# A change to a kernel

A Trainium2 kernel in Tile. Each change is traced through the code before it is run; then its result is given, and at the end why.

## The inputs

From the reference program:

~~~python
kernel_name = 'mk_adaln_ffn_d1_seqx_r2_178a76'
~~~

The reference program's inputs, by name, type and shape:

~~~text
x: float32 [2, 2048, 512]
cond_1024: float32 [2, 512]
L0_cond_weight: float32 [512, 512]
L0_ffn_gate_w: float32 [2, 512]
L0_ffn_w1: float32 [2, 512, 2048]
L0_ffn_b1: float32 [2, 2048]
L0_ffn_w2: float32 [2, 2048, 512]
L0_ffn_b2: float32 [2, 512]
L0_ffn_sw1: float32 [512, 2048]
L0_ffn_sb1: float32 [2048]
L0_ffn_sw2: float32 [2048, 512]
L0_ffn_sb2: float32 [512]
~~~

## The kernel

This version passes the check below. Parts that the changes do not touch are left out, as marked.

~~~python
import math
from contextlib import ExitStack
import concourse.bass as bass
import concourse.tile as tile
from concourse import mybir
from concourse.bass import ts
from concourse._compat import with_exitstack
F32 = mybir.dt.float32
I32 = mybir.dt.int32
AF = mybir.ActivationFunctionType
ALU = mybir.AluOpType
@with_exitstack
def kernel_body(
    ctx: ExitStack,
    tc: tile.TileContext,
    xT: bass.AP,
    x: bass.AP,
    condT: bass.AP,
    cw: bass.AP,
    gate: bass.AP,
    w1: bass.AP,
    w2: bass.AP,
# ... lines 23 to 27 left out
):
    nc = tc.nc
    P = 128
    D, N = xT.shape
    B = condT.shape[2]
    E = gate.shape[0]
    H = sw1.shape[1]
    assert E == 2
    KD = D // P
    K2 = KD // 2
    T = 512
    NT = N // T
    TPB = NT // B
    NB = N // P
    HC = H // P
    H2 = HC // 2
    GC = 4
    NG = H // (GC * P)
    U = 2 * T
    NU = N // U
    NLARGE = NU - 1
    MID = NLARGE * U
    MID2 = MID + T
    SMALL = MID2 + 2 * P
    NSMALL = 3
    L = SMALL + NSMALL * P
    NS = L // P
    SCALE = 1.0 / math.sqrt(D)
    EPS = 1e-8
    TIE = 2.0 ** -25
# ... lines 58 to 60 left out
    const = ctx.enter_context(tc.tile_pool(name="const", bufs=1))
    wpool = ctx.enter_context(tc.tile_pool(name="wpool", bufs=3))
    work = ctx.enter_context(tc.tile_pool(name="work", bufs=1))
    dram = ctx.enter_context(tc.tile_pool(name="dram", bufs=1, space=bass.MemoryType.DRAM))
    psum = ctx.enter_context(tc.tile_pool(name="psum", bufs=4, space=bass.MemoryType.PSUM))
    def bank(tag, name):
        return psum.tile([P, T], F32, tag=tag, name=name)
    def io(name, shape=None):
        return work.tile(shape or [P, D], F32, tag="io", name=name, bufs=4)
    zs_all = work.tile([P, 7, K2, T], F32, tag="zs", name="zs_all")
    B11, T1, T2, T4, B21, B22, B12 = range(7)
    def zslot(i, W=T):
        return zs_all[:, i].rearrange("p k w -> p (k w)")[:, : K2 * W].rearrange("p (k w) -> p k w", k=K2)
    zD = dram.tile([N + P, D], F32, name="zD")
    zTD = [dram.tile([P, KD, U], F32, name=f"zTD{u}") for u in range(NU)]
    accD = dram.tile([N + P, D], F32, name="accD")
    s1S = dram.tile([1, H2, P, 4, K2, P], F32, name="s1S")
    s2S = dram.tile([1, 4, P, H2, D // 2], F32, name="s2S")
    s1E = dram.tile([E, H2, P, 4, K2, P], F32, name="s1E")
    s2E = dram.tile([E, 4, P, H2, D // 2], F32, name="s2E")
    H4 = H2 // 2
    LV, MV = ("A11", "A12", "A22", "S1", "S2", "S3", "S4"), ("a11", "S2", "S3", "S1", "a22", "a12", "S4")
    w2S = dram.tile([1, 7, P, 7, H4, P], F32, name="w2S")
    w2E = dram.tile([E, 7, P, 7, H4, P], F32, name="w2E")
    zeroR = dram.tile([E, D], F32, name="zeroR")
    zeroC = dram.tile([E, P, KD], F32, name="zeroC")
    cond_sb = const.tile([P, KD, B], F32, name="cond_sb")
    nc.sync.dma_start(cond_sb, condT)
    cw_sb = wpool.tile([P, KD, D], F32, tag="w2", name="cw_sb")
# ... lines 90 to 92 left out
    def load_xT(u):
        xt[u] = work.tile([P, KD, U], F32, tag=f"h{u % 2}", name=f"xt{u}")
        for t in range(2):
            nc.sync.dma_start(xt[u][:, :, ts(t, T)], xT_v[:, :, u * U + t * T : u * U + (t + 1) * T])
    xt[0] = work.tile([P, KD, U], F32, tag="h0", name="xt0")
# ... lines 98 to 102 left out
    b1_sb = const.tile([P, E + 1, HC], F32, name="b1_sb")
    nc.scalar.dma_start(b1_sb, b1T.rearrange("e p c -> p e c"))
    gate_sb = wpool.tile([P, E, D], F32, tag="w1", name="gate_sb")
    nc.scalar.dma_start(gate_sb, gate.unsqueeze(0).to_broadcast([P, E, D]))
    b2_sb = wpool.tile([P, D], F32, tag="w1", name="b2_sb")
    nc.scalar.dma_start(b2_sb[: E + 1, :], b2)
    ident = const.tile([P, P], F32, name="ident")
# ... lines 110 to 114 left out
    before = const.tile([P, P], F32, name="before")
# ... lines 116 to 120 left out
    ones = const.tile([P, P], F32, name="ones")
# ... lines 122 to 126 left out
    tok_i = const.tile([P, NB], I32, name="tok_i")
    nc.gpsimd.iota(tok_i, pattern=[[P, NB]], base=0, channel_multiplier=1)
    tok_f = const.tile([P, NB], F32, name="tok_f")
    nc.vector.tensor_copy(tok_f, tok_i)
    col_i = const.tile([P, P], I32, name="col_i")
    nc.gpsimd.iota(col_i, pattern=[[1, P]], base=0, channel_multiplier=0)
    col_f = const.tile([P, P], F32, name="col_f")
    nc.vector.tensor_copy(col_f, col_i)
    pad_f = const.tile([P, 1], F32, name="pad_f")
    nc.vector.tensor_scalar(pad_f, tok_f[:, :1], float(N + 1), None, add)
    def sums(o, a11, a12, a21, a22):
        s1, s2, s3, s4 = o
        nc.vector.tensor_add(s1, a21, a22)
        nc.vector.tensor_sub(s2, s1, a11)
        nc.vector.tensor_sub(s3, a11, a21)
        nc.vector.tensor_sub(s4, a12, s2)
    ys = const.tile([P, KD, B], F32, name="ys")
    nc.vector.tensor_scalar_mul(ys, cond_sb, SCALE)
    cws = work.tile([P, B, KD, D], F32, tag="O", name="cws")
    def modulate(b):
        for k in range(KD):
            nc.vector.tensor_scalar_mul(cws[:, b, k, :], cw_sb[:, k, :], ys[:, k, b : b + 1])
    def halves(w):
        return [w[:, j * K2 : (j + 1) * K2, i * K2 * P : (i + 1) * K2 * P] for i in range(2) for j in range(2)]
    def sums0(b, tile):
        sums([tile[:, i] for i in range(4)], *halves(cws[:, b]))
        return tile
    modulate(0)
    cwS = {0: sums0(0, wpool.tile([P, 4, K2, K2 * P], F32, tag="w2", name="cwS0"))}
    ys2 = const.tile([P, KD, B], F32, name="ys2")
    nc.vector.tensor_mul(ys2, ys, ys)
    cw2 = wpool.tile([P, KD, D], F32, tag="w2", name="cw2")
    for k in range(KD):
        nc.scalar.activation(cw2[:, k, :], cw_sb[:, k, :], AF.Square)
    dd = const.tile([P, KD, B], F32, name="dd")
    bsum = const.tile([P, KD], F32, name="bsum")
    def modulation_parts():
        var = const.tile([P, KD, B], F32, name="var")
# ... lines 165 to 167 left out
        vr = work.tile([P, D], F32, tag="zrow", name="vr", bufs=2)
# ... lines 169 to 174 left out
        root = const.tile([P, KD, B], F32, name="root")
        nc.scalar.activation(root, var, AF.Sqrt)
        d0 = const.tile([P, KD, B], F32, name="d0")
        nc.vector.reciprocal(d0, root)
        nt = const.tile([P, KD, B], F32, name="nt")
# ... lines 180 to 185 left out
        for o in range(KD):
            nc.tensor.matmul(
                pb[:, o : o + 1], b2_sb[: E + 1, ts(o, P)], ones[: E + 1, :1], start=True, stop=True
            )
        nc.vector.tensor_copy(bsum, pb[:, :KD])
        yield
    modulation = modulation_parts()
    gdiff = work.tile([P, D], F32, tag="zrow", name="gdiff", bufs=2)
    def job1(e, c):
        r = work.tile([P, KD, 2, P], F32, tag="cr", name="r1", bufs=2)
        for i in range(2):
            nc.gpsimd.dma_start(
                r[:, :, i, :], w1[e][:, ts(c + i * H2, P)].rearrange("(k p) h -> p k h", p=P)
            )
        def make():
            o = work.tile([P, 4, K2, P], F32, tag="cs", name="o1", bufs=2)
            lo, hi = slice(0, K2), slice(K2, KD)
            sums([o[:, i] for i in range(4)], r[:, lo, 0], r[:, hi, 0], r[:, lo, 1], r[:, hi, 1])
            nc.gpsimd.dma_start(s1E[e, c], o)
        return make
    def job2(src, dst, c, eng):
        r = work.tile([P, 2, D], F32, tag="cr", name="r2", bufs=2)
        eng.dma_start(r, src.rearrange("(i c p) d -> c p i d", p=P, i=2)[c])
        def make():
            o = work.tile([P, 4, D // 2], F32, tag="cs", name="o2", bufs=2)
            lo, hi = slice(0, D // 2), slice(D // 2, D)
            sums([o[:, i] for i in range(4)], r[:, 0, lo], r[:, 1, lo], r[:, 0, hi], r[:, 1, hi])
            nc.gpsimd.dma_start(dst.rearrange("s p c d -> c p s d")[c], o)
        return make
    def split_twice(src, q, dst, tiles, stored=None, store=None, then=None):
        r, S, Y = tiles()
        nc.gpsimd.dma_start(r, src.rearrange("(j k q p) d -> q p (j k) d", p=P, q=H4, k=2)[q])
        if stored is not None:
            for k in range(2):
                nc.gpsimd.dma_start(S[:, :, k], stored.rearrange("s p (k q) d -> q k p s d", q=H4)[q, k])
        yield
        half = slice(0, D // 2), slice(D // 2, D)
        if stored is None:
            sums(
                [S[:, i] for i in range(4)],
                r[:, 0:2, half[0]], r[:, 2:4, half[0]], r[:, 0:2, half[1]], r[:, 2:4, half[1]],
            )
            for k in range(2):
                nc.gpsimd.dma_start(store.rearrange("s p (k q) d -> q k p s d", q=H4)[q, k], S[:, :, k])
            yield
        def group(l0, n, x, y):
            out = dst[l0 : l0 + n].rearrange("l p m q d -> q m p l d")[q]
            s2_, s3_, s1_, s4_ = (y[:, :, i] for i in range(4))
            sums((s1_, s2_, s3_, s4_), x(0, 0), x(1, 0), x(0, 1), x(1, 1))
            for i, m in enumerate(("S2", "S3", "S1", "S4")):
                nc.gpsimd.dma_start(out[MV.index(m)], y[:, :, i])
            for m, k, c in (("a11", 0, 0), ("a22", 1, 1), ("a12", 1, 0)):
                nc.gpsimd.dma_start(out[MV.index(m)], x(k, c))
        group(3, 4, lambda k, m: S[:, :, k, ts(m, P)], Y)
        yield
        y = work.tile([P, 2, 4, P], F32, tag="cs", name="yr", bufs=2)
        rj = r.rearrange("p (j k) d -> p j k d", k=2)
        group(0, 2, lambda k, m: rj[:, :, k, ts(m, P)], y)
        y2 = work.tile([P, 1, 4, P], F32, tag="cs", name="yr2", bufs=2)
        group(2, 1, lambda k, m: rj[:, 1:2, k, D // 2 + m * P : D // 2 + (m + 1) * P], y2)
        yield
        if then:
            then(r)
            yield
    part = {}
    rb1 = const.tile([P, E, HC], F32, name="rb1")
    nc.vector.tensor_scalar_max(rb1, b1_sb[:, :E, :], 0.0)
    zero_late = []
    def zeros_add(e, q, r):
        if q == 0:
            part[e] = work.tile([P, D], F32, tag="zrow", name=f"part{e}", bufs=2)
        for i in range(4):
            s = rb1[:, e, i * H4 + q : i * H4 + q + 1]
            if q == 0 and i == 0:
                nc.vector.tensor_scalar_mul(part[e], r[:, i, :], s)
            else:
                nc.vector.scalar_tensor_tensor(part[e], r[:, i, :], s, part[e], ALU.mult, add)
        if q == H4 - 1:
            zero_late.append(lambda: zeros_end(e))
    def zeros_end(e):
        pc = bank("pa", f"pcr{e}")
        nc.tensor.matmul(pc[:1, :D], ones[:, :1], part[e], start=True, stop=True)
        row = io(f"crow{e}")
        nc.vector.tensor_copy(row[:1, :], pc[:1, :D])
        nc.gpsimd.dma_start(zeroR[1 - e].unsqueeze(0), row[:1, :])
        pc = bank("pa", f"pcc{e}")
        for o in range(KD):
            nc.tensor.matmul(pc[:, o : o + 1], part[e][:, ts(o, P)], ones[:, :1], start=True, stop=True)
        col = const.tile([P, KD], F32, name=f"ccol{e}")
        nc.vector.tensor_copy(col, pc[:, :KD])
        nc.gpsimd.dma_start(zeroC[1 - e], col)
    class Jobs:
        def __init__(self, jobs):
            self.jobs, self.make = jobs, None
        def step(self):
            make, self.make = self.make, (self.jobs.pop(0)() if self.jobs else None)
            if make:
                make()
    shared_jobs = Jobs([lambda c=c: job2(sw2, s2S[0], c, nc.sync) for c in range(H2)])
    expert_jobs = Jobs([lambda e=e, c=c: job1(e, c) for e in range(E) for c in range(H2)])
    def job_tiles(r):
        def tiles():
            a = [wpool.tile([P, 4 * D], F32, tag="w2", name=f"job{i}") for i in range(3)]
            return (
                a[0].rearrange("p (i d) -> p i d", i=4),
                a[1].rearrange("p (s k d) -> p s k d", s=4, k=2),
                a[2].rearrange("p (l m d) -> p l m d", l=4, m=4),
            )
        return tiles
    def z_tiles():
        flat = zs_all.rearrange("p s k w -> p (s k w)")
        n = 4 * D
        at = [flat[:, (1 + 2 * i) * n // 2 : (3 + 2 * i) * n // 2] for i in range(3)]
        return (
            at[0].rearrange("p (i d) -> p i d", i=4),
            at[1].rearrange("p (s k d) -> p s k d", s=4, k=2),
            at[2].rearrange("p (l m d) -> p l m d", l=4, m=4),
        )
    def shared_split():
        for q in range(H4):
            yield from split_twice(sw2, q, w2S[0], z_tiles, stored=s2S[0])
    def expert_split():
        for e in range(E):
            for q in range(H4):
                yield from split_twice(
                    w2[e], q, w2E[e], job_tiles(q), store=s2E[e], then=lambda r: zeros_add(e, q, r)
                )
    shared_split, expert_split = shared_split(), expert_split()
    def split_step(which):
        for f in zero_late[:]:
            zero_late.remove(f)
            f()
        next(which, None)
    score = const.tile([P, NB], F32, name="score")
    mask = const.tile([P, NB], F32, name="mask")
    zt = {}
    def rows_of(u, j, tag="pa"):
        pt = bank(tag, f"pt{u}_{j}")
        for k in range(KD):
            nc.tensor.transpose(pt[:, ts(k, P)], zt[u][:, k, ts(j, P)], ident)
        zr = io(f"zr{u}_{j}")
        nc.scalar.copy(zr, pt)
        junk = work.tile([P, D], F32, tag="zp", name=f"junk{u}_{j}")
        c = u * (U // P) + j
        nc.vector.scalar_tensor_tensor(
            junk, zr, 1.0, gdiff, ALU.mult, ALU.mult, accum_out=score[:, c : c + 1],
        )
        nc.gpsimd.dma_start(zD[ts(c, P), :], zr)
    def z_sums(W=T):
        z = [zslot(i, W) for i in range(7)]
        nc.vector.tensor_sub(z[T1], z[B12], z[B11])
        nc.vector.tensor_sub(z[T2], z[B22], z[T1])
        nc.vector.tensor_sub(z[B12], z[B22], z[B12])
        nc.vector.tensor_sub(z[T4], z[B21], z[T2])
    def load_z(u):
        for slot, k, t in ((B11, 0, 0), (B21, K2, 0), (B22, K2, T), (B12, 0, T)):
            nc.gpsimd.dma_start(zslot(slot), zTD[u][:, k : k + K2, t : t + T])
    lo, hi, t0, t1 = slice(0, K2), slice(K2, KD), slice(0, T), slice(T, U)
    def z_unit(u):
        b = u * U // (N // B)
        x_ = xt[u]
        z_ = zt[u] = work.tile([P, KD, U], F32, tag=f"h{2 + u % 2}", name=f"zt{u}")
        rows = list(range(U // P)) if u > 0 else []
        a11, a12, a21, a22 = halves(cws[:, b])
        s1, s2, s3, s4 = (cwS[b][:, i] for i in range(4))
        x11, x12, x21, x22 = x_[:, lo, t0], x_[:, lo, t1], x_[:, hi, t0], x_[:, hi, t1]
        x1, x2, x4 = (
            work.tile([P, K2, T], F32, tag=tag, name=f"x{i}_{u}", bufs=2)
# ... lines 354 to 368 left out
        def temps(tag):
            return [work.tile([P, T], F32, tag=tag, name=f"z{tag}{u}_{i}", bufs=2) for i in range(K2)]
        def scaled(o, i, k):
            nc.scalar.mul(o, i, dd[:, k, b : b + 1])
        c1, u2, u3 = temps("s1"), temps("u2"), temps("u3")
# ... lines 374 to 403 left out
        if u == 1:
            cwS[1] = sums0(1, wpool.tile([P, 4, K2, K2 * P], F32, tag="w2", name="cwS1"))
# ... lines 406 to 425 left out
    def small(name, shape=None, dtype=F32):
        return const.tile(shape or [P, 1], dtype, name=name)
    def sort_parts():
# ... lines 429 to 470 left out
        NPC = NLARGE + 2 + NSMALL
# ... lines 472 to 479 left out
        yield
        def step(acc, r, at, by, name):
            jump = small(name, [P, NB])
            nc.vector.tensor_scalar(jump, r, at, by, ALU.is_ge, ALU.mult)
            nc.vector.tensor_add(acc, acc, jump)
        def line(name, of, by, plus):
            v = small(name)
            nc.vector.tensor_scalar(v, of, by, plus, ALU.mult, add)
            return v
# ... lines 489 to 493 left out
        by = line("by0", ua, -1.0, float(MID + T))
        nc.vector.tensor_sub(by, by, tb)
        step(pos0, r0, ua, by, "j0")
        at = small("at1")
# ... lines 498 to 502 left out
        at = line("at2", ua, -1.0, float(MID))
# ... lines 504 to 517 left out
        lo = small("lo", [P, NB])
        nc.vector.tensor_copy(lo, lo_i)
        hi = small("hi", [P, NB])
# ... lines 521 to 526 left out
        G = 4
# ... lines 528 to 551 left out
        box["idx"] = idx
        yield
    sort = sort_parts()
    late = []
    def begin_late(n):
        for i in range(min(n, len(late))):
            if not isinstance(late[i], list):
                late[i] = [late[i]()]
    def run_late(n, ahead=2):
        begin_late(n)
        for _ in range(min(n, len(late))):
            late.pop(0)[0]()
        begin_late(ahead)
    def unit(name, W, src, bias, row, hooks, after):
        V = 2 * W
        def half_bank(tag, name):
            return bank(tag, name)[:, :W]
        weights, a2, d2, ws, split = src
        h11, h22, h21, h12 = (
            work.tile([P, H2, W], F32, tag=f"h{i}", name=f"h{i}{name}") for i in range(4)
        )
        last = None
        ws = list(ws) + [weights(c) for c in range(len(ws), 2)]
        for c in range(H2):
            if c == 0:
                ws[0][1]()
            if c + 1 < H2:
                ws[c + 1][1]()
            if len(ws) < min(c + 3, H2):
                ws.append(weights(c + 2))
            w = ws[c][0]
            def product(ps, wi, zi, start, stop, w=w):
                for k in range(K2):
                    nc.tensor.matmul(
                        ps, w[:, wi + k, :], zslot(zi, W)[:, k, :],
                        start=(start and k == 0), stop=(stop and k == K2 - 1),
                        skip_group_check=not start,
                    )
            def temp(tag):
                return work.tile([P, W], F32, tag=tag, name=f"{tag}{name}_{c}", bufs=2)
            def relu(o, i, half, c=c):
                hc = c + half * H2
                nc.scalar.activation(o, i, AF.Relu, bias=bias[:, hc : hc + 1], scale=1.0)
            s1, u2, u3 = temp("s1"), temp("u2"), temp("u3")
# ... lines 596 to 604 left out
            relu(h11[:, c, :], p1, 0)
            for f in hooks.get(("in", c), ()):
                f()
            p7 = half_bank("pa", f"p7{name}_{c}")
            product(p7, 10, B12, True, True)
            nc.vector.tensor_add(u3, p7, u2)
            p5 = half_bank("po", f"p5{name}_{c}")
            product(p5, 6, T1, True, True)
            nc.vector.tensor_add(h22[:, c, :], p5, u3)
            relu(h22[:, c, :], h22[:, c, :], 1)
            p4 = half_bank("pa", f"p4{name}_{c}")
            product(p4, 4, T4, True, True)
            nc.vector.tensor_add(h21[:, c, :], p4, u3)
            relu(h21[:, c, :], h21[:, c, :], 1)
            def last(c=c, p5=p5, u2=u2, product=product, relu=relu):
                product(p5, 12, B22, False, True)
                nc.vector.tensor_add(h12[:, c, :], p5, u2)
                relu(h12[:, c, :], h12[:, c, :], 0)
            if c > 0:
                run_late(2)
            for f in hooks.get(c, ()):
                f()
        last()
        run_late(len(late))
        o_t = work.tile([P, KD, V], F32, tag="O", name=f"o{name}")
        lo, hi, t0, t1 = slice(0, K2), slice(K2, KD), slice(0, W), slice(W, V)
        o11, o12, o21, o22 = o_t[:, lo, t0], o_t[:, lo, t1], o_t[:, hi, t0], o_t[:, hi, t1]
        def at(name):
            for f in hooks.get(name, ()):
                f()
        left, right = slice(0, D // 2), slice(D // 2, D)
        def layer2_once():
            def product(tag, j, wsrc, h, ps=None):
                w = wpool.tile([P, H2, D // 2], F32, tag="w2", name=f"w2{name}_{j}")
                nc.sync.dma_start(w, wsrc)
                start = ps is None
                if start:
                    ps = [half_bank(tag, f"q{j}{name}_{i}") for i in range(K2)]
# ... lines 643 to 648 left out
                return ps
            def block_sums(o, x0, x1):
                for c in range(0, H2, 2):
                    nc.vector.tensor_sub(o[:, c : c + 2, :], x0[:, c : c + 2, :], x1[:, c : c + 2, :])
            def tt(o, ps, v):
                for i in range(K2):
                    nc.vector.tensor_add(o[:, i], ps[i], v[:, i])
            def stt(o, ps, b, v):
                for i in range(K2):
                    nc.vector.scalar_tensor_tensor(o[:, i], ps[i], b[:, i : i + 1], v[:, i], add, add)
# ... lines 659 to 667 left out
            for i in range(K2):
                nc.scalar.activation(o11[:, i], q1[i], AF.Identity, bias=row[:, i : i + 1], scale=1.0)
            block_sums(h12, h22, h12)
            at("m1")
            block_sums(h22, h22, h11)
            q7 = product("pa", 7, d2(2), h12)
            block_sums(h21, h21, h22)
            q6 = product("po", 6, d2(1), h22)
            at("m2")
            tt(o21, q6, o22)
            nc.vector.tensor_add(o12, o12, o21)
            tt(o21, q7, o21)
            q5 = product("po", 5, d2(0), h11)
            at("m3")
            stt(o22, q5, row[:, K2:], o21)
            stt(o12, q5, row[:, :K2], o12)
            q4 = product("pa", 4, a2(1)[:, :, right], h21)
            at("m4")
            stt(o21, q4, row[:, K2:], o21)
        def layer2_twice():
            Q = W // 2
            c1, c2 = (work.tile([P, K2, W], F32, tag="cr", name=f"c{i}{name}", bufs=2) for i in range(2))
            def quarter(x):
                return x.rearrange("p k w -> p (k w)").rearrange("p (c q) -> p c q", q=Q)
            places = [quarter(zslot(i, W)) for i in range(7)] + [quarter(c1)]
            def difference(o, x0, x1):
                return [
                    lambda c=c: nc.vector.tensor_sub(o[:, c : c + 2, :], x0[:, c : c + 2, :], x1[:, c : c + 2, :])
                    for c in range(0, H2, 2)
                ]
            class Operand:
                def __init__(self, x, at):
                    left, right = slice(0, Q), slice(Q, W)
                    b11, b12, b21, b22 = x[:, :H4, left], x[:, :H4, right], x[:, H4:, left], x[:, H4:, right]
                    t1, t2, t4 = (places[i] for i in at[:3])
                    t3 = places[at[3]] if len(at) > 3 else b12
                    self.of = {"a11": b11, "S1": t1, "S2": t2, "S3": t3, "a22": t4, "a12": b21, "S4": b22}
                    self.sums = [
                        lambda: nc.vector.tensor_sub(t1, b12, b11),
                        lambda: nc.vector.tensor_sub(t2, b22, t1),
                        lambda: nc.vector.tensor_sub(t3, b22, b12),
                        lambda: nc.vector.tensor_sub(t4, b21, t2),
                    ]
            x1, x3, x2 = Operand(h11, (0, 1, 2, 3)), Operand(h22, (4, 5, 6, 7)), Operand(h21, (0, 1, 2, 3))
            x5, x7 = Operand(h11, (4, 5, 6, 7)), Operand(h12, (1, 2, 3))
            x6, x4 = Operand(h22, (4, 5, 6)), Operand(h21, (1, 2, 3))
            def plus(o, x, b=None):
                if b is None:
                    return [lambda: nc.vector.tensor_add(o, o, x)]
                return [
                    lambda i=i: nc.vector.scalar_tensor_tensor(
                        o[:, i], o[:, i], b[:, i : i + 1], x[:, i], add, add
                    )
                    for i in range(K2)
                ]
            def seven(step, l, x, o, fill):
                w = []
                for i, (m0, m1) in enumerate(((0, 4), (4, 7))):
                    t = wpool.tile([P, m1 - m0, H4, P], F32, tag="w2", name=f"w2{name}_{step}_{i}")
                    nc.sync.dma_start(t, split(LV.index(l))[:, m0 * H4 * P : m1 * H4 * P].rearrange(
                        "p (m c d) -> p m c d", c=H4, d=P))
                    w += [t[:, m] for m in range(m1 - m0)]
                o11, o12, o21, o22 = (o[:, i, j * Q : (j + 1) * Q] for i in range(2) for j in range(2))
                fill, n = list(fill), 0
                def product(m, tag=None, ps=None):
                    start = ps is None
                    if start:
                        ps = bank(tag, f"{m}{name}_{step}")[:, :Q]
                    for c in range(H4):
                        nc.tensor.matmul(
                            ps, w[MV.index(m)][:, c, :], x.of[m][:, c, :],
                            start=(start and c == 0), stop=(c == H4 - 1), skip_group_check=not start,
                        )
                    return ps
                def more():
                    nonlocal n
                    n += 1
                    upto = -(-len(fill) * n // 7)
                    for f in fill[len(done) : upto]:
                        f()
                        done.append(f)
                    at(("n", step, n))
                def temp(tag):
                    return work.tile([P, Q], F32, tag=tag, name=f"{tag}{name}_{step}", bufs=2)
                done = []
                s1, u2, u3 = temp("s1"), temp("u2"), temp("s1")
                p1 = product("a11", "po")
                nc.scalar.copy(s1, p1)
                more()
                p5 = product("S1", "po")
                more()
                p6 = product("S2", "pa")
                nc.vector.tensor_add(u2, p6, s1)
                more()
                p7 = product("S3", "pa")
                nc.vector.tensor_add(u3, p7, u2)
                nc.vector.tensor_add(o22, p5, u3)
                more()
                p4 = product("a22", "pa")
                nc.vector.tensor_add(o21, p4, u3)
                more()
                product("a12", ps=p1)
                nc.scalar.copy(o11, p1)
                more()
                product("S4", ps=p5)
                nc.vector.tensor_add(o12, p5, u2)
                more()
            at("m0")
            for f in x1.sums:
                f()
            rlo, rhi = row[:, :K2], row[:, K2:]
            seven(1, "A11", x1, o21, x3.sums)
            seven(3, "S4", x3, o12, difference(h11, h12, h11) + x2.sums)
            seven(2, "A12", x2, o11, difference(h12, h22, h12) + x5.sums)
            seven(5, "S1", x5, o22, difference(h22, h22, h11) + x7.sums)
            at("m2")
            seven(7, "S3", x7, c1, difference(h21, h21, h22) + x6.sums)
            seven(6, "S2", x6, c2, x4.sums + plus(o12, o22) + plus(o22, c1) + plus(o11, o21, rlo))
            at("m3")
            seven(4, "A22", x4, c2, plus(o21, c2) + plus(o12, o21, rlo)
                  + plus(o22, o21, rhi) + plus(o21, c1))
            at("m4")
            for f in plus(o21, c2, rhi):
                f()
        if split is None:
            layer2_once()
        else:
            layer2_twice()
        def put(j):
            then = after(j)
            def rest():
                pt = bank("pa", f"po{name}_{j}")
                for k in range(KD):
                    nc.tensor.transpose(pt[:, ts(k, P)], o_t[:, k, ts(j, P)], ident)
                then(pt)
            return rest
# ... lines 804 to 806 left out
    def piece(name, zt, n, load, bias, hooks, after):
        po = [bank("po", f"po{name}_{j}") for j in range(n // P)]
        prev = None
        def layer2(wt, h, g, thens=None):
            for j in range(n // P):
                for c in range(GC):
                    nc.tensor.matmul(
                        po[j], h[:, c, ts(j, P)], wt[:, c, :],
                        start=(g == 0 and c == 0), stop=(g == NG - 1 and c == GC - 1),
                    )
                if thens:
                    thens[j](po[j])
        for g in range(NG):
            wa, wb = load(g)
            h = work.tile([P, GC, T], F32, tag=f"h{g % 2}", name=f"h{name}_{g}")
# ... lines 822 to 839 left out
    def hosted(name, zt, load, bias, after):
        W = 2 * P
        po = []
        ws = [load(0, W)]
        def step(c):
            w = ws[c]
            if c + 1 < H2:
                ws.append(load(c + 1, W))
            if c == 0:
                po.append(bank("po", f"po{name}"))
            h = work.tile([P, 2, P], F32, tag="hs", name=f"h{name}_{c}", bufs=2)
            ph = bank("pa", f"ph{name}_{c}")
            for i in range(2):
                for k in range(KD):
                    nc.tensor.matmul(
                        ph[:, ts(i, P)], w[:, k * W + i * P : k * W + (i + 1) * P], zt[:, k, :],
                        start=(k == 0), stop=(k == KD - 1),
                    )
            for i in range(2):
                hc = 2 * c + i
                nc.scalar.activation(
                    h[:, i, :], ph[:, ts(i, P)], AF.Relu, bias=bias[:, hc : hc + 1], scale=1.0
                )
            def second():
                for i in range(2):
                    at = KD * W + i * D
                    nc.tensor.matmul(
                        po[0], h[:, i, :], w[:, at : at + D],
                        start=(c == 0 and i == 0), stop=(c == H2 - 1 and i == 1),
                    )
                if c == H2 - 1:
                    after(0)(po[0])
            box[name] = second
        hooks = {("in", c): [lambda c=c: step(c)] for c in range(H2)}
        hooks.update({c: [lambda: box.pop(name)()] for c in range(H2)})
        return hooks
    def shared_after(u):
        def after(j):
            c = u * (U // P) + j
            xr = io(f"xr{c}")
            nc.gpsimd.dma_start(xr, x[ts(c, P), :])
            def then(pt):
                nc.vector.tensor_add(xr, pt, xr)
                nc.gpsimd.dma_start(accD[ts(c, P), :], xr)
            return then
        return after
    def stored(a1, d1, name):
        def weights(c):
            w = wpool.tile([P, 14, P], F32, tag="w1", name=f"w1{name}_{c}")
            nc.sync.dma_start(w[:, 0:4, :], a1(c))
            nc.sync.dma_start(w[:, 4:6, :], a1(c + H2)[:, K2:, :])
            nc.sync.dma_start(w[:, 6:14, :], d1(c))
            return w, lambda: None
        return weights
    def shared_a1(c):
        return sw1[:, ts(c, P)].rearrange("(k p) h -> p k h", p=P)
    def made(c):
        w = wpool.tile([P, 14, P], F32, tag="w1", name=f"w1m_{c}")
        a21 = work.tile([P, K2, P], F32, tag="hs", name=f"a21_{c}", bufs=2)
        nc.sync.dma_start(w[:, 0:4, :], shared_a1(c))
        nc.sync.dma_start(w[:, 4:6, :], shared_a1(c + H2)[:, K2:, :])
        nc.sync.dma_start(a21, shared_a1(c + H2)[:, :K2, :])
        def make():
            sums([w[:, 6 + 2 * i : 8 + 2 * i] for i in range(4)], w[:, 0:2], w[:, 2:4], a21, w[:, 4:6])
            nc.gpsimd.dma_start(s1S[0, c].rearrange("p s k h -> p (s k) h"), w[:, 6:14])
        return w, make
    def shared_weights(u):
        return made if u == 0 else stored(
            shared_a1, lambda c: s1S[0, c].rearrange("p s k h -> p (s k) h"), f"s{u}"
        )
    def shared_src(u, ws):
        return (
            shared_weights(u),
            lambda i: sw2.rearrange("(i c p) d -> i p c d", p=P, i=2)[i],
            lambda s: s2S[0, s],
            ws,
            (lambda l: w2S[0, l].rearrange("p m q d -> p (m q d)")) if u > 0 else None,
        )
    pieces = [(k * U, U) for k in range(NLARGE)] + [(MID, T), (MID2, 2 * P)]
    pieces += [(SMALL + j * P, P) for j in range(NSMALL)]
    def begin(k):
# ... lines 921 to 924 left out
        b1p = work.tile([P, HC], F32, tag="b1p", name=f"b1p{k}", bufs=3)
        nc.sync.dma_start(b1p, b1T[bass.ds(ev, 1), :, :].rearrange("e p c -> p (e c)"))
        if pieces[k][1] >= T:
            zero = work.tile([P, KD], F32, tag="zc", name=f"zc{k}", bufs=2)
            nc.sync.dma_start(zero, zeroC[bass.ds(ev, 1)].rearrange("e p k -> p (e k)"))
        else:
            zero = work.tile([P, D], F32, tag="zrow", name=f"zrow{k}", bufs=2)
            nc.sync.dma_start(zero, zeroR[bass.ds(ev, 1), :].to_broadcast([P, D]))
        return ev, b1p, zero
    def gather(r, c):
        nc.gpsimd.indirect_dma_start(
            out=r, out_offset=None, in_=zD[:, :],
            in_offset=bass.IndirectOffsetOnAxis(ap=box["idx"][:, c : c + 1], axis=0),
        )
    def turn(name, rows, to):
        for q in range(KD):
            pt = bank("pa", f"pst{name}_{q}")
            for j, r in enumerate(rows):
                nc.tensor.transpose(pt[:, ts(j, P)], r[:, ts(q, P)], ident)
            nc.scalar.copy(to(q), pt[:, : len(rows) * P])
    def prepare_unit(k):
        s0, n = pieces[k]
        W = n // 2
        slots = {(0, 0): B11, (1, 0): B21, (1, 1): B22, (0, 1): B12}
        def m0():
            rows = []
            for i in range(2):
                t = work.tile([P, 2, D], F32, tag="cs", name=f"rows{k}_{i}", bufs=2)
                rows += [t[:, 0], t[:, 1]]
            rows += [work.tile([P, D], F32, tag="u3", name=f"row{k}_{i}", bufs=2) for i in range(2)]
            rows += [io(f"zr{k}_{j}") for j in range(2)]
            rows = rows[: n // P]
            for j, r in enumerate(rows):
                gather(r, s0 // P + j)
            box["rows"] = rows
        def half(t):
            rows = box["rows"][t * (W // P) : (t + 1) * (W // P)]
            turn(f"{k}_{t}", rows, lambda q: zslot(slots[q // K2, t], W)[:, q % K2, :])
# ... lines 963 to 968 left out
    def prepare_rows(k, key, tile_of, at0, at1):
        s0, n = pieces[k]
        def first():
            zt = tile_of()
            rows = [io(f"zr{k}_{j}") for j in range(n // P)]
            for j, r in enumerate(rows):
                gather(r, s0 // P + j)
            box[key] = zt, rows, begin(k)
        def second():
            zt, rows, _ = box[key]
            turn(f"{k}", rows, lambda q: zt[:, q, :n])
        return {at0: [first], at1: [second]}
    def zp_tile():
        return work.tile([P, KD, 2 * P], F32, tag="zp", name="zp")
    def merge(*ds):
        out = {}
        for d in ds:
            for k, v in d.items():
                out.setdefault(k, []).extend(v)
        return out
    def routed_after(k, zero=None):
        def after(j):
            c = pieces[k][0] // P + j
            at = bass.IndirectOffsetOnAxis(ap=box["idx"][:, c : c + 1], axis=0)
            ar = io(f"ar{c}")
            nc.gpsimd.indirect_dma_start(out=ar, out_offset=None, in_=accD[:, :], in_offset=at)
            if zero is not None:
                nc.vector.tensor_add(ar, ar, zero)
            def then(pt):
                nc.vector.tensor_add(ar, pt, ar)
                nc.gpsimd.indirect_dma_start(out=out[:, :], out_offset=at, in_=ar, in_offset=None)
            return then
        return after
    LARGE, HALF, SMALLS = NLARGE, NLARGE + 1, NLARGE + 2
    def sort_step():
        next(sort, None)
    def routed_weights(k, ev):
        one = one_of(ev)
        return stored(
            lambda c: w1[one, :, ts(c, P)].rearrange("e (k p) h -> p (e k) h", p=P),
            lambda c: s1E[one, c].rearrange("e p s k h -> p (e s k) h"),
            f"r{k}",
        )
    def one_of(ev):
        return bass.ds(ev, 1)
    def first_weights(get):
        def do():
            weights = get()
            box["ws"] = [weights(c) for c in range(3)]
        return {"m2": [do]}
    def next_routed(k):
        return merge(prepare_unit(k), first_weights(lambda: routed_weights(k, box["b"][0])))
    def next_small(k, at0=("n", 3, 1), at1=("n", 4, 5)):
        return prepare_rows(k, "zp", zp_tile, at0, at1)
    box["ws"] = []
    for u in range(NU):
        if u == 0:
            shared_jobs.step()
            hooks = {c: [shared_jobs.step, sort_step] for c in range(H2)}
            hooks[0] = [shared_jobs.step, lambda: [rows_of(NU - 1, j) for j in range(4, U // P)]]
            hooks["in", 0] = [lambda: [rows_of(NU - 1, j) for j in range(4)]]
            def beside():
                sort_step()
                for _ in range(3):
                    next(shared_split, None)
                    expert_jobs.step()
            hooks.update({f"m{i}": [beside] for i in range(5)})
            hooks["m3"] = [beside, lambda: load_z(1)]
            hooks["m4"] = [lambda: z_sums()] + 5 * [expert_jobs.step] + [sort_step]
        else:
            hooks = {c: [lambda: split_step(expert_split)] for c in range(H2)}
            hooks.update({("in", c): [lambda: split_step(expert_split)] for c in range(H2)})
            if u == 1:
                hooks = merge(hooks, {c: [sort_step] for c in range(H2)})
        if 0 < u < NU - 1:
            hooks = merge(hooks, {
                ("n", 6, 7): [lambda: load_z(u + 1)],
                ("n", 4, 6): [lambda: z_sums()],
            })
        if u + 1 < NU:
            hooks = merge(hooks, first_weights(lambda: shared_weights(u + 1)))
        else:
            hooks = merge(hooks, next_routed(0), next_small(SMALLS))
        unit(f"s{u}", T, shared_src(u, box["ws"]), b1_sb[:, E, :], bsum, hooks, shared_after(u))
    def hosted_small(k):
        zp, _, (ev, b1s, zrow) = box["zp"]
        own = one_of(ev)
        def load(c, W):
            w = wpool.tile([P, KD * W + 2 * D], F32, tag="w2", name=f"ws{k}_{c}")
            nc.sync.dma_start(
                w[:, : KD * W].rearrange("p (k h) -> p k h", k=KD),
                w1[own, :, ts(c, W)].rearrange("e (k p) h -> p (e k) h", p=P),
            )
            nc.sync.dma_start(
                w[:, KD * W :].rearrange("p (c d) -> p c d", c=2),
                w2[own, ts(c, W), :].rearrange("e (c p) d -> p (e c) d", p=P),
            )
            return w
# ... lines 1067 to 1070 left out
        src = (
            routed_weights(k, ev),
            lambda j: w2.rearrange("e (i c p) d -> e i p c d", p=P, i=2)[one, j].rearrange(
                "e p c d -> p (e c) d"
            ),
            lambda s: s2E[one, s].rearrange("e p c d -> p (e c) d"),
# ... lines 1077 to 1087 left out
    zt, _, (ev, b1p, zrow) = box["zp"]
    one = one_of(ev)
    def load(g):
        a = work.tile([P, KD, GC * P], F32, tag=f"h{2 + g % 2}", name=f"w1l_{g}")
        nc.sync.dma_start(a, w1[one, :, ts(g, GC * P)].rearrange("e (k p) h -> p (e k) h", p=P))
        c = wpool.tile([P, GC, D], F32, tag="w2", name=f"w2l_{g}")
        nc.sync.dma_start(c, w2[one, ts(g, GC * P), :].rearrange("e (c p) d -> p (e c) d", p=P))
        return a, c
    piece("l", zt, n, load, b1p, {}, routed_after(HALF, zrow))
    run_late(len(late))
def kernel(x, cond_1024, L0_cond_weight, L0_ffn_gate_w, L0_ffn_w1, L0_ffn_b1,
# ... lines 1099 to 1103 left out
    B, S, D = a["x"].shape
    P = 128
    KD = D // P
    E, H = a["L0_ffn_b1"].shape
    def rows_to_partitions(m):
        return m.reshape(m.shape[0], -1, P).transpose(2, 1, 0)
# ... lines 1110 to 1126 left out
    for name, v in ins:
        v = np.ascontiguousarray(v)
        arrays[name] = v
        args.append(nc.dram_tensor(name, v.shape, mybir.dt.from_np(v.dtype), kind="ExternalInput").ap())
    args.append(nc.dram_tensor("out", (B * S + P, D), F32, kind="ExternalOutput").ap())
# ... lines 1132 to 1137 left out
~~~

## The check

Each version is built for the chip and then run in the instruction-level simulator with its race detector on. The run must end, and the outputs must be finite and agree with the reference within bounds. A version can fail by a data race, a semaphore race, a deadlock, NaN or inf, wrong values, a read of memory that it has not written, or a refusal by the build. The simulator fills memory that was never written with NaN and refuses most reads of bytes that still belong to an earlier tile. Tile gives a tile its slot at its first write; tiles of one tag take their slots in the order in which the code first writes them, while other ready work may be reordered; a deadlock over slots is found when the kernel is built.

## Change 1, to the kernel above

~~~diff
--- before.py
+++ after.py
@@ -203,32 +203,13 @@
             sums([o[:, i] for i in range(4)], r[:, lo, 0], r[:, hi, 0], r[:, lo, 1], r[:, hi, 1])
             nc.gpsimd.dma_start(s1E[e, c], o)
         return make
-    def job2(src, dst, c, eng):
-        r = work.tile([P, 2, D], F32, tag="cr", name="r2", bufs=2)
-        eng.dma_start(r, src.rearrange("(i c p) d -> c p i d", p=P, i=2)[c])
-        def make():
-            o = work.tile([P, 4, D // 2], F32, tag="cs", name="o2", bufs=2)
-            lo, hi = slice(0, D // 2), slice(D // 2, D)
-            sums([o[:, i] for i in range(4)], r[:, 0, lo], r[:, 1, lo], r[:, 0, hi], r[:, 1, hi])
-            nc.gpsimd.dma_start(dst.rearrange("s p c d -> c p s d")[c], o)
-        return make
-    def split_twice(src, q, dst, tiles, stored=None, store=None, then=None):
-        r, S, Y = tiles()
-        nc.gpsimd.dma_start(r, src.rearrange("(j k q p) d -> q p (j k) d", p=P, q=H4, k=2)[q])
-        if stored is not None:
-            for k in range(2):
-                nc.gpsimd.dma_start(S[:, :, k], stored.rearrange("s p (k q) d -> q k p s d", q=H4)[q, k])
-        yield
-        half = slice(0, D // 2), slice(D // 2, D)
-        if stored is None:
-            sums(
-                [S[:, i] for i in range(4)],
-                r[:, 0:2, half[0]], r[:, 2:4, half[0]], r[:, 0:2, half[1]], r[:, 2:4, half[1]],
-            )
-            for k in range(2):
-                nc.gpsimd.dma_start(store.rearrange("s p (k q) d -> q k p s d", q=H4)[q, k], S[:, :, k])
-            yield
-        def group(l0, n, x, y):
+    def split_twice(todo):
+        def load(src, q, *_):
+            r, S, Y = (wpool.tile([P, 4 * D], F32, tag="w2", name=f"job{i}") for i in range(3))
+            r = r.rearrange("p (i d) -> p i d", i=4)
+            nc.gpsimd.dma_start(r, src.rearrange("(j k q p) d -> q p (j k) d", p=P, q=H4, k=2)[q])
+            return r, S.rearrange("p (s k d) -> p s k d", s=4, k=2), Y.rearrange("p (l m d) -> p l m d", l=4, m=4)
+        def group(dst, q, l0, n, x, y):
             out = dst[l0 : l0 + n].rearrange("l p m q d -> q m p l d")[q]
             s2_, s3_, s1_, s4_ = (y[:, :, i] for i in range(4))
             sums((s1_, s2_, s3_, s4_), x(0, 0), x(1, 0), x(0, 1), x(1, 1))
@@ -236,16 +217,27 @@
                 nc.gpsimd.dma_start(out[MV.index(m)], y[:, :, i])
             for m, k, c in (("a11", 0, 0), ("a22", 1, 1), ("a12", 1, 0)):
                 nc.gpsimd.dma_start(out[MV.index(m)], x(k, c))
-        group(3, 4, lambda k, m: S[:, :, k, ts(m, P)], Y)
+        held = load(*todo[0])
         yield
-        y = work.tile([P, 2, 4, P], F32, tag="cs", name="yr", bufs=2)
-        rj = r.rearrange("p (j k) d -> p j k d", k=2)
-        group(0, 2, lambda k, m: rj[:, :, k, ts(m, P)], y)
-        y2 = work.tile([P, 1, 4, P], F32, tag="cs", name="yr2", bufs=2)
-        group(2, 1, lambda k, m: rj[:, 1:2, k, D // 2 + m * P : D // 2 + (m + 1) * P], y2)
-        yield
-        if then:
-            then(r)
+        a, b = slice(0, D // 2), slice(D // 2, D)
+        for i, (src, q, dst, store, then) in enumerate(todo):
+            r, S, Y = held
+            sums([S[:, i] for i in range(4)], r[:, 0:2, a], r[:, 2:4, a], r[:, 0:2, b], r[:, 2:4, b])
+            if store is not None:
+                for k in range(2):
+                    nc.gpsimd.dma_start(store.rearrange("s p (k q) d -> q k p s d", q=H4)[q, k], S[:, :, k])
+            yield
+            group(dst, q, 3, 4, lambda k, m: S[:, :, k, ts(m, P)], Y)
+            yield
+            y = work.tile([P, 2, 4, P], F32, tag="cs", name="yr", bufs=2)
+            rj = r.rearrange("p (j k) d -> p j k d", k=2)
+            group(dst, q, 0, 2, lambda k, m: rj[:, :, k, ts(m, P)], y)
+            y2 = work.tile([P, 1, 4, P], F32, tag="cs", name="yr2", bufs=2)
+            group(dst, q, 2, 1, lambda k, m: rj[:, 1:2, k, D // 2 + m * P : D // 2 + (m + 1) * P], y2)
+            if then:
+                then(q, r)
+            if i + 1 < len(todo):
+                held = load(*todo[i + 1])
             yield
     part = {}
     rb1 = const.tile([P, E, HC], F32, name="rb1")
@@ -281,41 +273,22 @@
             make, self.make = self.make, (self.jobs.pop(0)() if self.jobs else None)
             if make:
                 make()
-    shared_jobs = Jobs([lambda c=c: job2(sw2, s2S[0], c, nc.sync) for c in range(H2)])
     expert_jobs = Jobs([lambda e=e, c=c: job1(e, c) for e in range(E) for c in range(H2)])
-    def job_tiles(r):
-        def tiles():
-            a = [wpool.tile([P, 4 * D], F32, tag="w2", name=f"job{i}") for i in range(3)]
-            return (
-                a[0].rearrange("p (i d) -> p i d", i=4),
-                a[1].rearrange("p (s k d) -> p s k d", s=4, k=2),
-                a[2].rearrange("p (l m d) -> p l m d", l=4, m=4),
-            )
-        return tiles
-    def z_tiles():
-        flat = zs_all.rearrange("p s k w -> p (s k w)")
-        n = 4 * D
-        at = [flat[:, (1 + 2 * i) * n // 2 : (3 + 2 * i) * n // 2] for i in range(3)]
-        return (
-            at[0].rearrange("p (i d) -> p i d", i=4),
-            at[1].rearrange("p (s k d) -> p s k d", s=4, k=2),
-            at[2].rearrange("p (l m d) -> p l m d", l=4, m=4),
-        )
-    def shared_split():
-        for q in range(H4):
-            yield from split_twice(sw2, q, w2S[0], z_tiles, stored=s2S[0])
-    def expert_split():
-        for e in range(E):
-            for q in range(H4):
-                yield from split_twice(
-                    w2[e], q, w2E[e], job_tiles(q), store=s2E[e], then=lambda r: zeros_add(e, q, r)
-                )
-    shared_split, expert_split = shared_split(), expert_split()
-    def split_step(which):
-        for f in zero_late[:]:
-            zero_late.remove(f)
-            f()
-        next(which, None)
+    split_jobs = [(sw2, q, w2S[0], None, None) for q in range(H4)]
+    for e in range(E):
+        split_jobs += [
+            (w2[e], q, w2E[e], s2E[e], lambda q, r, e=e: zeros_add(e, q, r)) for q in range(H4)
+        ]
+    def split_hooks(n):
+        steps = split_twice([split_jobs.pop(0) for _ in range(n)])
+        def step():
+            for f in zero_late[:]:
+                zero_late.remove(f)
+                f()
+            next(steps, None)
+        hooks = {c: [step] for c in range(H2 - 1)}
+        hooks.update({("in", c): [step] for c in range(H2 - 1)})
+        return hooks
     score = const.tile([P, NB], F32, name="score")
     mask = const.tile([P, NB], F32, name="mask")
     zt = {}
@@ -570,6 +543,25 @@
         h11, h22, h21, h12 = (
             work.tile([P, H2, W], F32, tag=f"h{i}", name=f"h{i}{name}") for i in range(4)
         )
+        Q = W // 2
+        def quarter(x):
+            return x.rearrange("p k w -> p (k w)").rearrange("p (c q) -> p c q", q=Q)
+        places = [quarter(zslot(i, W)) for i in range(7)]
+        class Operand:
+            def __init__(self, x, at):
+                left, right = slice(0, Q), slice(Q, W)
+                b11, b12, b21, b22 = x[:, :H4, left], x[:, :H4, right], x[:, H4:, left], x[:, H4:, right]
+                t1, t2, t4 = (places[i] for i in at[:3])
+                t3 = places[at[3]] if len(at) > 3 else b12
+                self.of = {"a11": b11, "S1": t1, "S2": t2, "S3": t3, "a22": t4, "a12": b21, "S4": b22}
+                self.sums = [
+                    lambda: nc.vector.tensor_sub(t1, b12, b11),
+                    lambda: nc.vector.tensor_sub(t2, b22, t1),
+                    lambda: nc.vector.tensor_sub(t3, b22, b12),
+                    lambda: nc.vector.tensor_sub(t4, b21, t2),
+                ]
+        if split is not None:
+            x1 = Operand(h11, (0, 1, 2, 3))
         last = None
         ws = list(ws) + [weights(c) for c in range(len(ws), 2)]
         for c in range(H2):
@@ -623,6 +615,9 @@
             if c > 0:
                 run_late(2)
             for f in hooks.get(c, ()):
+                f()
+        if split is not None:
+            for f in x1.sums:
                 f()
         last()
         run_late(len(late))
@@ -685,30 +680,14 @@
             at("m4")
             stt(o21, q4, row[:, K2:], o21)
         def layer2_twice():
-            Q = W // 2
             c1, c2 = (work.tile([P, K2, W], F32, tag="cr", name=f"c{i}{name}", bufs=2) for i in range(2))
-            def quarter(x):
-                return x.rearrange("p k w -> p (k w)").rearrange("p (c q) -> p c q", q=Q)
-            places = [quarter(zslot(i, W)) for i in range(7)] + [quarter(c1)]
+            places.append(quarter(c1))
             def difference(o, x0, x1):
                 return [
                     lambda c=c: nc.vector.tensor_sub(o[:, c : c + 2, :], x0[:, c : c + 2, :], x1[:, c : c + 2, :])
                     for c in range(0, H2, 2)
                 ]
-            class Operand:
-                def __init__(self, x, at):
-                    left, right = slice(0, Q), slice(Q, W)
-                    b11, b12, b21, b22 = x[:, :H4, left], x[:, :H4, right], x[:, H4:, left], x[:, H4:, right]
-                    t1, t2, t4 = (places[i] for i in at[:3])
-                    t3 = places[at[3]] if len(at) > 3 else b12
-                    self.of = {"a11": b11, "S1": t1, "S2": t2, "S3": t3, "a22": t4, "a12": b21, "S4": b22}
-                    self.sums = [
-                        lambda: nc.vector.tensor_sub(t1, b12, b11),
-                        lambda: nc.vector.tensor_sub(t2, b22, t1),
-                        lambda: nc.vector.tensor_sub(t3, b22, b12),
-                        lambda: nc.vector.tensor_sub(t4, b21, t2),
-                    ]
-            x1, x3, x2 = Operand(h11, (0, 1, 2, 3)), Operand(h22, (4, 5, 6, 7)), Operand(h21, (0, 1, 2, 3))
+            x3, x2 = Operand(h22, (4, 5, 6, 7)), Operand(h21, (0, 1, 2, 3))
             x5, x7 = Operand(h11, (4, 5, 6, 7)), Operand(h12, (1, 2, 3))
             x6, x4 = Operand(h22, (4, 5, 6)), Operand(h21, (1, 2, 3))
             def plus(o, x, b=None):
@@ -773,8 +752,6 @@
                 nc.vector.tensor_add(o12, p5, u2)
                 more()
             at("m0")
-            for f in x1.sums:
-                f()
             rlo, rhi = row[:, :K2], row[:, K2:]
             seven(1, "A11", x1, o21, x3.sums)
             seven(3, "S4", x3, o12, difference(h11, h12, h11) + x2.sums)
@@ -913,7 +890,7 @@
             lambda i: sw2.rearrange("(i c p) d -> i p c d", p=P, i=2)[i],
             lambda s: s2S[0, s],
             ws,
-            (lambda l: w2S[0, l].rearrange("p m q d -> p (m q d)")) if u > 0 else None,
+            lambda l: w2S[0, l].rearrange("p m q d -> p (m q d)"),
         )
     pieces = [(k * U, U) for k in range(NLARGE)] + [(MID, T), (MID2, 2 * P)]
     pieces += [(SMALL + j * P, P) for j in range(NSMALL)]
@@ -1022,25 +999,17 @@
         return prepare_rows(k, "zp", zp_tile, at0, at1)
     box["ws"] = []
     for u in range(NU):
+        hooks = split_hooks((4, 3, 3, 2)[u])
+        if u < 3:
+            hooks = merge(hooks, {c: [sort_step] for c in range(H2)})
+        if u > 0:
+            hooks = merge(hooks, {c: [expert_jobs.step] for c in range(1, 7)})
         if u == 0:
-            shared_jobs.step()
-            hooks = {c: [shared_jobs.step, sort_step] for c in range(H2)}
-            hooks[0] = [shared_jobs.step, lambda: [rows_of(NU - 1, j) for j in range(4, U // P)]]
-            hooks["in", 0] = [lambda: [rows_of(NU - 1, j) for j in range(4)]]
-            def beside():
-                sort_step()
-                for _ in range(3):
-                    next(shared_split, None)
-                    expert_jobs.step()
-            hooks.update({f"m{i}": [beside] for i in range(5)})
-            hooks["m3"] = [beside, lambda: load_z(1)]
-            hooks["m4"] = [lambda: z_sums()] + 5 * [expert_jobs.step] + [sort_step]
-        else:
-            hooks = {c: [lambda: split_step(expert_split)] for c in range(H2)}
-            hooks.update({("in", c): [lambda: split_step(expert_split)] for c in range(H2)})
-            if u == 1:
-                hooks = merge(hooks, {c: [sort_step] for c in range(H2)})
-        if 0 < u < NU - 1:
+            hooks = merge(hooks, {
+                ("in", 0): [lambda: [rows_of(NU - 1, j) for j in range(4)]],
+                0: [lambda: [rows_of(NU - 1, j) for j in range(4, U // P)]],
+            })
+        if u < NU - 1:
             hooks = merge(hooks, {
                 ("n", 6, 7): [lambda: load_z(u + 1)],
                 ("n", 4, 6): [lambda: z_sums()],
~~~

### Trace

1. Hunks in order.
   - `job2` goes, and with it the `cr`/`cs` tiles that filled `s2S`. `split_twice(todo)` now loads r, S and Y from tag `w2`; `then(q, r)` takes q.
   - `shared_jobs`, `job_tiles`, `z_tiles` and both split generators go. `split_jobs` and `split_hooks(n)` come in.
   - `Operand`, `places` and `x1` move to the head of `unit`. `x1.sums` now runs before `last()`.
   - `layer2_twice` appends `quarter(c1)` to `places`.
   - `shared_src` gives a split for u = 0 too, so unit 0 uses `layer2_twice`.
   - The unit loop hands out split steps, `sort_step` for u < 3, `expert_jobs.step` for u > 0 at c = 1..6, and `rows_of` for u = 0.

2. Sizes. `(4, 3, 3, 2)[u]` fits NU = 4, and 12 jobs = H4 + 2·H4 gives H4 = 4, H2 = 8. `pt[:, ts(k, P)]` filling one bank of 512 fits D = 512, KD = 4, K2 = 2. Each `w2` job tile is 4·512·4 = 8192 bytes.

3. Do the split steps suffice? A generator of n jobs needs 1 + 3n steps: 13, 10, 7. Keys c = 0..6 and ("in", 0..6) give 14. `zero_late` for expert 0 is appended in unit 2's step 4 and run in step 5; for expert 1 in unit 3's step 7, run in step 8. The lambdas bind `e=e` and receive q, so no late binding. All fits.

4. Is `w2S` complete before unit 0 reads it? Groups (3,4), (0,2) and (2,1) cover l = 0..6, with seven m each, for q = 0..3, all by step 13 = ("in", 6). The `seven` loads follow in code and Tile tracks the DRAM tile. `s2S` is now unwritten, but its printed reader is the `d2` used by `layer2_once`, not reached when split is set. Clean.

5. `w2` slots, three of them. `r` of job i+1 is written only after `then(q, r)`, the last access to `r` of job i; S and Y likewise follow their predecessors. No `w2` job tile stays live into layer 2, since each unit's generator ends inside layer 1.

6. Does the moved `x1.sums` overwrite an operand of `last()`? It writes `places[0..3]`, slots B11, T1, T2, T4. `last()` reads `zslot(B22)`, slot 5. h11 is complete after c = 7. Earlier PE reads of slots 0–3 are tracked as WAR. Disjoint.

7. Unit 0's `load_z(1)` at ("n", 6, 7) fills slots 0, 4, 5, 6, after x6 is finished with 4..6. `z_sums` at ("n", 4, 6) writes 1, 2, 3, 6, after the a22, S1 and S2 products of x4 that read them. The tracked order covers these.

8. `expert_jobs`: 16 jobs need 17 steps; 3 × 6 = 18 are given, so `s1E` is complete by unit 3's c = 5, before "m2" reads it. What is live between units, though? `step` loads the next job, then makes the previous one. In unit 1, steps 1..6 load jobs 0..5 and make jobs 0..4. Job 5's `r1` (tag `cr`, bufs=2) is loaded, and its make waits for unit 2, c = 1.

9. Unit 1's layer 2 meanwhile has `c1, c2 = (work.tile([P, K2, W], F32, tag="cr", ... bufs=2)`. First-write order on `cr`: r1 of job 4, r1 of job 5, c1 (in `x3.sums`, as `places[7]`), c2 (in seven(6)), r1 of job 6. c1 takes job 4's slot and lives to `plus(o21, c1)` in seven(4). c2 needs job 5's slot, which the `sums` of job 5 must free; those are written in code after all of unit 1's layer 2. Three live tiles contend for two slots. The old code drained these jobs in unit 0, whose `layer2_once` allocates no `cr` in its printed lines.

10. Can reordering free it? Make 5 must run on VectorE ahead of c2's first write `nc.vector.tensor_add(o22, p5, u3)`. It writes `o1` of tag `cs`, whose earlier first writes include `yr` and `yr2` of unit 2's step 4 (key 1 lists `step` before `expert_jobs.step`). Those need unit 2's first `r` in `w2`, behind seven(4)'s two tiles. With c2 blocked, seven(6)'s second tile stays held, because S4 waits on the read of p5. seven(4)'s first tile could be released if its a11, S1, S2, S3 products run early. So an escape would need scheduling across the whole rest of unit 1 into unit 2's second chunk. It is not excluded by tag order, but in code order the cycle is closed: c2 waits on make 5, which stands behind c2. Unit 2 into unit 3 repeats it with job 11.

11. `sort_step` order in unit 0. `merge` extends lists in order, so key 0 becomes [split step, `sort_step`, `rows_of` for j = 4..7]. The old `hooks[0]` had no `sort_step`. The first sort part now stands before the writes of the last four `score` columns through `accum_out=score[:, c : c + 1]`. If that part reads `score`, it reads unwritten bytes, and Tile cannot order a read after a write that comes later in code. The opening lines of `sort_parts` are left out, so whether its first part reads `score` is not shown.

12. Remaining places. `part` in `zrow` takes slots after `vr` and `gdiff`; `gdiff`'s last use is in unit 0. The operands of the new sums are all SBUF VectorE inputs starting at partition 0. Parts of `begin` and of `prepare_unit`, and the fifth `src` element for routed units, are left out and not judged.

13. Weighing. The `cr` contention of steps 8–9 stands on printed lines and would be met when the kernel is built, unless the scheduler pulls job 5's sums far forward. The `score` read of step 11 would come at run time and depends on unseen lines. The forecast is that the build finds a slot deadlock on `cr`; the unwritten `score` read is the second candidate.

Verdict before the run: it deadlocks (chance of passing: 14 in 100).

### Result

The version deadlocked.

~~~text
DeadlockException: Deadlock detected!
Tile c1s1_2533 (needed by I-2851, InstTensorTensor from kernel.py::743) is waiting for a slot of tag 'cr' of pool 'work' (bufs=2); all of that tag's slots are held by c0s1_2532, r1_2472.
Tile w1s2_3_2981 (needed by I-2982, InstDMACopy from kernel.py::866) is waiting for a slot of tag 'w1' of pool 'wpool' (bufs=3); all of that tag's slots are held by w1s2_0_2750, w1s2_1_2754, w1s2_2_2758.
Tile job0_2957 (needed by I-2960, InstDMACopy from kernel.py::210) is waiting for a slot of tag 'w2' of pool 'wpool' (bufs=3); all of that tag's slots are held by w2s1_4_0_2876, w2s1_4_1_2878, w2s1_6_1_2819.
If the tiles on a line above must be live at the same time, raise bufs= for their tag or give some of them another tag.
  line 1101, in kernel: with tile.TileContext(nc) as tc:
~~~

## Trying a fix

Steps 8 to 10 found this fault. The first line's `c1s1_2533` is the tile called `c2` in `layer2_twice`, needed by `tensor_add(o22, p5, u3)`; `r1_2472` is the job that unit 1 loads but leaves unmade. The `w1` and `w2` lines show unit 2 stuck behind it. Step 11's early `sort_step` is mended too.

~~~diff
--- before.py
+++ after.py
@@ -272,4 +272,8 @@
         def step(self):
             make, self.make = self.make, (self.jobs.pop(0)() if self.jobs else None)
+            if make:
+                make()
+        def drain(self):
+            make, self.make = self.make, None
             if make:
                 make()
@@ -1002,7 +1006,7 @@
         hooks = split_hooks((4, 3, 3, 2)[u])
         if u < 3:
-            hooks = merge(hooks, {c: [sort_step] for c in range(H2)})
+            hooks = merge(hooks, {c: [sort_step] for c in range(1 if u == 0 else 0, H2)})
         if u > 0:
-            hooks = merge(hooks, {c: [expert_jobs.step] for c in range(1, 7)})
+            hooks = merge(hooks, {c: [expert_jobs.step] for c in range(1, 7)}, {H2 - 1: [expert_jobs.drain]})
         if u == 0:
             hooks = merge(hooks, {
~~~

`drain` at chunk 7 makes the pending job before layer 2, so both `cr` slots are free for its two temporaries. Sixteen jobs go as 6, 6 and 4, complete before unit 3's `m2`. The sort keeps 7 + 8 + 8 = 23 steps, against 21 in the passing kernel, and starts after all `score` columns are written. The left-out sort and preparation lines, and unit 0's new second split, are the remaining risks; they weigh moderately. Chance of passing: 70 in 100.

The patched version passed the check.

The patched version passed and was not run on a chip. The patch cures the `cr` cycle. It gives up the overlap of a job's load with unit 1's or unit 2's layer 2. The `sort_step` hunk guesses at left-out lines of `sort_parts`, and no run tested it alone. "against 21 in the passing kernel" is wrong: the hooks give 7 + 4 + 1 in unit 0 and 8 in unit 1, at most 20.

## Why change 1 failed

The rule comes from the check's stated slot order and from Tile's refusal at build: the slots of a tag go in the code order of first writes, so a tile loaded before a phase that takes every slot of its tag has to be able to get its last use before the phase's tile that needs its slot is first written. A last use that stands later in the code serves only if Tile can move it ahead. Here job 5's make stands in unit 2, behind `c2`'s first write in unit 1's layer 2, and the kernel's `tc.manual_schedule()` keeps VectorE's instructions in code order. Before the change unit 0's hooks loaded and made all the expert jobs, ahead of the first `layer2_twice`, in unit 1. `layer2_once` shows no `cr` tile.

On a chip. The build stops while the instructions are being ordered, so no program exists and nothing reaches a chip.

The trace in hindsight. The forecast of a slot deadlock on `cr` was right. Step 9 decided it, with step 8's count, and step 10 closed the cycle in code order. Step 10's escape, that "seven(4)'s first tile could be released", did not come about: the message shows that tile still held when the build stopped. Step 11's doubt was never tested: the patched version starts `sort_step` at c = 1 in unit 0, and its pass does not show whether the first part reads `score`. The repeat with job 11 in step 10 was not reached in the failing build; the patched version drains unit 2 as well.

To carry over. When pipelined load-then-make jobs are moved next to a phase that takes all slots of the same tag, count the loads and makes before that phase, and check that no tile still loaded at its start waits for a make that stands after the phase in the code and that Tile cannot move ahead.
